# A change to a kernel

A Trainium2 kernel in raw Bass. Each change is traced through the code before it is run; then its result is given, and at the end why.

## The inputs

From the reference program:

~~~python
kernel_name = 'mk_seq_postln_d2_jaxref_r8_0e98e3'
~~~

The reference program's inputs, by name, type and shape:

~~~text
L0_attn_x: float32 [8, 256, 256]
L0_attn_w_qkv: float32 [256, 768]
L0_attn_w_out: float32 [256, 256]
L0_attn_ln_scale: float32 [16]
L0_attn_ln_bias: float32 [16]
L0_ffn_w_gate: float32 [1024, 256]
L0_ffn_w_up: float32 [1024, 256]
L0_ffn_w_down: float32 [256, 1024]
L1_attn_wq: float32 [256, 256]
L1_attn_wk: float32 [256, 256]
L1_attn_wv: float32 [256, 256]
L1_attn_wo: float32 [256, 256]
L1_attn_rel_pos: float32 [127, 8]
L1_ffn_router_w: float32 [8, 256]
L1_ffn_w_gate: float32 [8, 256, 176]
L1_ffn_w_up: float32 [8, 256, 176]
L1_ffn_w_down: float32 [8, 176, 256]
L1_ffn_sw_gate: float32 [256, 704]
L1_ffn_sw_up: float32 [256, 704]
L1_ffn_sw_down: float32 [704, 256]
L1_ffn_shared_gate_w: float32 [256]
~~~

## The kernel

This version passes the check below. Parts that the changes do not touch are left out, as marked.

~~~python
from contextlib import ExitStack
import concourse.bass as bass
from concourse import mybir
ALU = mybir.AluOpType
ACT = mybir.ActivationFunctionType
F32 = mybir.dt.float32
F32R = mybir.dt.float32r
AX_X = mybir.AxisListType.X
P = 128
T = 2048
E = 256
S = 256
KT = E // P
EPS = 1e-5
ROWS = 2 * S
# ... lines 16 to 18 left out
H2, D2 = 32, 8
MAXPOS = 64
TABLE = 2 * MAXPOS - 1
F1 = 1024
NEXP, IE, SI = 8, 176, 704
TILES1 = F1 // P
TILES3 = -(-(NEXP * IE + SI) // P)
UNIT = 2 * KT * P + E
GATES = NEXP + 1
QSCALE = -float(D2) ** -0.5
def program(nc, x, rope, ln, aw0, wu1, aw2, rel, wu3, router, sel, out):
    with ExitStack() as ctx:
        def sem(name):
            return ctx.enter_context(nc.semaphore(name))
        def sb(name, width, dt=F32):
            return ctx.enter_context(nc.sbuf_tensor(name, [P, width], dt))
        def cut(buf, at, shape, parts=P):
            n = 1
            for s in shape:
                n *= s
            v = buf[0:parts, at:at + n]
            if len(shape) == 2:
                return v.rearrange("p (a b) -> p a b", a=shape[0])
            if len(shape) == 3:
                return v.rearrange("p (a b c) -> p a b c", a=shape[0], b=shape[1])
            if len(shape) == 4:
                return v.rearrange("p (a b c d) -> p a b c d", a=shape[0], b=shape[1], c=shape[2])
            return v
        x1 = nc.dram_tensor("x1", [T, E], F32, kind="Internal").ap()
        x2 = nc.dram_tensor("x2", [T, E], F32, kind="Internal").ap()
        x3 = nc.dram_tensor("x3", [T, E], F32, kind="Internal").ap()
        ediag = nc.dram_tensor("ediag", [1, ROWS], F32, kind="Internal").ap()
        with nc.sbuf_tensor("before", [P, (TILES3 - 3) * 2 * UNIT], F32), nc.sbuf_tensor(
                "ring", [P, 4 * UNIT], F32) as ring:
            pass
        WU = ctx.enter_context(nc.sbuf_tensor("WU", [P, TILES3, 2, UNIT], F32R))
        AW = ctx.enter_context(nc.sbuf_tensor("AW", [P, 2, KT, 1024], F32R))
        RT = sb("RT", 9216, F32R)
        G = sb("G", 11392)
        wraw = sb("wraw", UNIT)
        small = sb("small", 704)
        ident = sb("ident", P)
        nb = sb("nb", 2 * S)
        lnt = sb("lnt", 2 * D0)
        ropet = sb("ropet", 2 * 16)
        routh = sb("routh", KT * GATES, F32R)
# ... lines 65 to 76 stand in the diff
        KS = RT[:, 6144:8192]
        XT_a = [cut(RT, 8192 + 512 * h, [KT, S]) for h in range(2)]
        spare = WU[:, TILES3 - 1].rearrange("p a n -> p (a n)")
        CT_a = [spare[:, 512 * h:512 * (h + 1)].rearrange("p (k t) -> p k t", k=KT) for h in range(2)]
        xt_in_f = cut(G, 0, [4, E])
        xr_f = cut(G, 1024, [4, E])
        xo_f = cut(G, 2048, [4, E])
        sg = cut(G, 3072, [2, 512])
        tt = cut(G, 4096, [3, 512])
        hf = cut(G, 5632, [3, 512])
# ... lines 87 to 94 stand in the diff
        minus_half = small[:, 56:120]
        hsum = small[:, 120:184]
        hvar = small[:, 184:248]
# ... lines 98 to 108 left out
        iterations = {0: 8, 1: 4, 2: 8, 3: 4}
        x_in = {0: x, 1: x1, 2: x2, 3: x3}
# ... lines 111 to 114 left out
            return ring[:, 768 * (p % 4):768 * (p % 4 + 1)].rearrange("p (h c) -> p h c", h=2)
        def prob(h):
# ... lines 117 to 127 stand in the diff
        B_QK = {0: (4, 7), 2: (6, 7)}
        B_CT = {0: 5, 2: 7}
        B_Y = {0: 5, 2: 6}
        C_BANKS = {0: (5, 6), 2: (7, 6, 7, 6)}
# ... lines 132 to 135 left out
        xt_loaded = sems("xt_loaded")
        xr_loaded = sems("xr_loaded")
        xt_turned = sems("xt_turned")
        xt_hi = sems("xt_hi")
        xt_ready = sems("xt_ready")
        y_ready = sems("y_ready", (0, 2))
# ... lines 142 to 146 left out
        stored = sems("stored")
        out_step = sems("out_step")
        qk_ready = sems("qk_ready", (0, 2))
        v_ready = sems("v_ready", (0, 2))
        split_hi = sems("split_hi", (0, 2))
        split_ready = sems("split_ready", (0, 2))
        v_staged = sems("v_staged", (0, 2))
        vp_ready = sems("vp_ready", (0, 2))
        heads_turned = sems("heads_turned", (0, 2))
        heads_q = sems("heads_q", (0, 2))
        heads_k = sems("heads_k", (0, 2))
# ... lines 158 to 168 left out
        hid_hi = sems("hid_hi", (1, 3))
        hid_ready = sems("hid_ready", (1, 3))
# ... lines 171 to 182 stand in the diff
        PIECES = 4
        PARTS = {0: 0, 1: PIECES * TILES1, 2: PIECES * TILES1 + iterations[1]}
        LOADS = {0: 0, 1: TILES1, 2: TILES1 + iterations[1]}
        IN_STEPS = 13
        ROUTE_STEPS = 10
        OUT_STEPS = {0: 4, 1: 3, 2: 6, 3: 3}
        def taken(eng, i, h):
            if h % 2:
                eng.wait_ge(probT_odd, H2 // 2 * i + (h + 1) // 2)
            else:
                eng.wait_ge(probT_even, H2 // 2 * i + h // 2 + 1)
        blk = ctx.enter_context(nc.Block())
        def apart(eng):
            eng.sem_inc(passed, 1)
        def passes(eng, n, body):
            body(0, True, 2)
            with eng.Fori(1, n - 2) as i:
# ... lines 200 to 207 stand in the diff
            return pe.matmul(o, ll, rh, start=False, stop=stop, skip_group_check=True)
        @blk.sync
        def _(sp):
            def rows(ap, i, nt):
                return ap[bass.ts(i, nt * P), :].rearrange("(t p) e -> p t e", p=P)
            sp.dma_start(WORK[:, 0:2048], aw0.rearrange("p k n -> p (k n)")).then_inc(aw0_raw, 16)
# ... lines 214 to 219 stand in the diff
                x_turned_in = xt_in_a if nt == 2 else xt_in_f
                x_added = xr_a if nt == 2 else xr_f
# ... lines 222 to 243 stand in the diff
                def weights(i):
                    if f == 0:
                        sp.wait_ge(raw_free, i + 1)
                        apart(sp)
                        sp.dma_start(wraw[:], wu1[bass.ts(i, 1), :, :].rearrange("a p n -> p (a n)")).then_inc(raw_ready, 16)
                    if f == 1:
                        sp.wait_ge(raw_free, LOADS[1] + i + 1)
                        apart(sp)
                        sp.dma_start(wraw[:, 0:512], aw2[:, bass.ts(i, 512)]).then_inc(raw_ready, 16)
# ... lines 253 to 263 left out
                def store(i):
                    sp.wait_ge(xo_ready[f], i + 1)
                    apart(sp)
                    sp.dma_start(rows(x_out[f], i, nt), normed).then_inc(stored[f], 16)
                def add_next(i):
                    sp.dma_start(x_added, rows(x_in[f], i, nt)).then_inc(xr_loaded[f], 16)
                turn_next(0)
                weights(0)
                with sp.Fori(1, n - 2 if nt == 2 else n - 1) as i:
                    turn_next(i)
                    weights(i)
                    store(i - 1)
# ... lines 276 to 281 stand in the diff
                    sp.wait_ge(raw_free, LOADS[2] + TILES3)
                    sp.dma_start(wraw[:], wu3[TILES3 - 1]).then_inc(raw_ready, 16)
                store(n - 1)
            sp.wait_ge(stored[3], 16 * iterations[3] + 16)
# ... lines 286 to 291 stand in the diff
                    for t in range(2):
                        m = pe.transpose(ps[:, B_XT, S * k + P * t:S * k + P * (t + 1)],
                                         xt_in_a[:, t, P * k:P * (k + 1)], ident[:])
                m.then_inc(xt_turned[f], 1)
            def qk(f, b, t):
                tok = slice(P * t, P * (t + 1))
                for k in range(KT):
                    m = product3(pe, ps[:, B_QK[f][t], :], XT_a[0][:, k, tok], XT_a[1][:, k, tok],
                                 AW[:, 0, k, 0:512], AW[:, 1, k, 0:512], k == 0, k == KT - 1)
                m.then_inc(qk_ready[f], 1)
            def v(f, b):
                for t in range(2):
                    tok = slice(P * t, P * (t + 1))
                    for k in range(KT):
                        m = product3(pe, ps[:, B_V, S * t:S * (t + 1)], XT_a[0][:, k, tok], XT_a[1][:, k, tok],
                                     AW[:, 0, k, 512:768], AW[:, 1, k, 512:768], k == 0, k == KT - 1)
                m.then_inc(v_ready[f], 1)
            def heads_out(f, b, n):
                pe.wait_ge(heads_q[f], 4 * b + n)
                pe.wait_ge(heads_k[f], 4 * b + n)
            def heads(f, b, n):
                for src, bank, out in ((QS, B_QT, heads_q[f]), (KS, B_KT, heads_k[f])):
                    w = src.bitcast(F32).rearrange("p (t g c) -> p t g c", t=2, g=8)
                    if n:
                        pe.wait_ge(out, 4 * b + n)
                    for g in range(2):
                        for t in range(2):
                            m = pe.transpose(ps[:, bank, S * g + P * t:S * g + P * (t + 1)],
                                             w[:, t, 2 * n + g, :], ident[:])
                    m.then_inc(heads_turned[f], 1)
# ... lines 322 to 347 left out
            def phase0():
# ... lines 349 to 422 left out
                pe.wait_ge(xt_ready[0], 1)
                for t in range(2):
                    qk(0, 0, t)
# ... lines 426 to 431 stand in the diff
                heads(0, 0, 0)
                qk(0, 1, 0)
                heads(0, 0, 1)
# ... lines 435 to 437 left out
                mix(n - 1, H0 // 4 - 1, False, 0)
                for c in range(2):
# ... lines 440 to 457 stand in the diff
                    r = slice(32 * j, 32 * j + 32)
                    if h % 8 == 0:
                        heads_out(2, i, h // 8 + 1)
                    if h >= 2 or not first:
                        pe.wait_ge(biased_ready, H2 * i + h - 1)
# ... lines 463 to 490 left out
                def one(i, first, left):
                    for h in range(H2):
# ... lines 493 to 523 left out
                        if left:
                            if h == 21:
                                qk(2, i + 1, 1)
                            if h == 25:
                                pe.wait_ge(split_ready[2], 4 * (i + 1) + 4)
                                v(2, i + 1)
                            if h == 27:
                                pe.wait_ge(v_staged[2], i + 2)
                                if not first:
                                    pe.wait_ge(out_step[2], OUT_STEPS[2] * (i - 1) + 5)
                                heads(2, i + 1, 0)
# ... lines 535 to 551 stand in the diff
                mix(n - 1, H2 // 4 - 1, False)
                for c in range(4):
# ... lines 554 to 560 stand in the diff
                        pe.wait_ge(prod_ready[f], tiles * i + j - 1)
                    for n, ready in enumerate((gate_ready[f], up_ready[f])):
# ... lines 563 to 569 stand in the diff
                            logits_turned(i)
                        if j == 1:
# ... lines 572 to 577 left out
                              ).then_inc(wcol_ready, 1)
                def down(i, j):
# ... lines 580 to 586 stand in the diff
                        m = product3(pe, ps[:, t // 2, E * (t % 2):E * (t % 2 + 1)], hh[:, tok], hl[:, tok],
                                     wd[0], wd[1], j == 0 and t % 2 == 0, j == tiles - 1)
                    m.then_inc(down_done[f], 1)
                def router_logits(i):
# ... lines 591 to 597 stand in the diff
                    m.then_inc(lgT_turned, 1)
                def logits_turned(i):
# ... lines 600 to 605 left out
                def router_columns(i):
# ... lines 607 to 609 left out
                    m.then_inc(cwT_turned, 1)
                    pe.wait_ge(cwT_ready, i + 1)
                def x_turn(b, k):
                    if k == 0:
                        pe.wait_ge(xt_loaded[f], 16 * b + 16)
# ... lines 615 to 620 stand in the diff
                        router_logits(i)
                    gate_up(i, 0)
                    gate_up(i, 1)
                    for j in range(2, tiles):
                        if j == tiles - 1 and f == 3:
# ... lines 626 to 643 stand in the diff
            phase2()
            pe.wait_ge(split_w, PARTS[2] + TILES3 - 1)
# ... lines 646 to 648 left out
        def _(act):
            def halves(bank):
                return ps[:, bank, :].rearrange("p (k t) -> p k t", k=2)
            def x_hi(f, b):
                act.wait_ge(xt_turned[f], b + 1)
                act.copy(XT_a[0], halves(B_XT)).then_inc(xt_hi[f], 1)
            def q_heads(f, b, n):
                act.wait_ge(heads_turned[f], 8 * b + 2 * n + 1)
# ... lines 657 to 669 stand in the diff
            def phase0():
                act.wait_ge(half_ready, 2)
                act.wait_ge(aw0_raw, 16)
                act.copy(AW[:, 0], WORK[:, 0:2048].rearrange("p (k n) -> p k n", k=KT)).then_inc(aw0_hi, 1)
# ... lines 674 to 680 left out
                def hi_parts(b):
                    act.wait_ge(in_step, IN_STEPS * b + 13)
                    n5 = SQ.rearrange("p (t w h d) -> p t w h d", t=2, w=2, h=H0)
                    for w, (dst, places) in enumerate(((QS, (0, 2)), (KS, (0, 1)))):
                        d5 = dst.rearrange("p (t h s d) -> p t h s d", t=2, h=H0, s=4)
                        for s in places:
                            act.copy(d5[:, :, :, s, :], n5[:, :, w]).then_inc(split_hi[0], 1)
# ... lines 688 to 743 left out
                    turned_heads(0, q)
                passes(act, n, one)
# ... lines 746 to 752 stand in the diff
                    act.wait_ge(biased_ready, H2 * i + h + 1)
# ... lines 754 to 758 left out
                def take(i, h, first):
                    act.wait_ge(probT_turned, H2 * i + h + 1)
# ... lines 761 to 773 stand in the diff
                        if h % 2 and (h > 2 or not first):
# ... lines 775 to 783 left out
                        if left:
                            if h in (18, 22):
                                hi_parts(i + 1, (h - 18) // 4)
                            if h == 26:
# ... lines 788 to 811 stand in the diff
                        act.copy(lgT, ps[0:GATES, 6, :]).then_inc(lgT_ready, 1)
# ... lines 813 to 817 left out
                    def hidden_hi(j):
# ... lines 819 to 825 stand in the diff
                        act.copy(CWT, ps[0:2 * GATES, 6, :]).then_inc(cwT_ready, 1)
# ... lines 827 to 833 stand in the diff
                x_hi(0, 0)
                x_hi(0, 1)
# ... lines 836 to 842 stand in the diff
            feed_forward(3, TILES3)
        @blk.vector
        def _(dve):
            def halves(bank):
                return ps[:, bank, :].rearrange("p (k t) -> p k t", k=2)
# ... lines 848 to 852 left out
            def add(f, b, nt, xr, banks):
# ... lines 854 to 872 left out
            def x_lo(f, b):
                dve.wait_ge(xt_hi[f], b + 1)
                dve.tensor_tensor(XT_a[1], halves(B_XT), XT_a[0].bitcast(F32), ALU.subtract).then_inc(xt_ready[f], 1)
            def context(f, b, n, d):
                nb = len(C_BANKS[f])
                dve.wait_ge(c_turned[f], nb * b + n + 1)
# ... lines 879 to 881 left out
                t, part = divmod(n, nb // 2)
                o = ctx_a[:, t, 16 * d * part:16 * d * (part + 1)].rearrange("p (h c) -> p h c", h=16)
                dve.tensor_tensor(o, v[:, :, 0:d], r.to_broadcast([P, 16, d]), ALU.mult).then_inc(ctx_done[f], 1)
# ... lines 885 to 891 stand in the diff
                dve.wait_ge(aw0_ready, 1)
                dve.wait_ge(consts, 32)
                n = iterations[0]
# ... lines 895 to 898 left out
                def rope_half(b, t):
# ... lines 900 to 902 left out
                    src = ps[:, B_QK[0][t], :].rearrange("p (h s e) -> p h s e", s=2, e=8)
# ... lines 904 to 927 left out
                def lo_parts(b):
                    n5 = SQ.rearrange("p (t w h d) -> p t w h d", t=2, w=2, h=H0)
                    for w, (dst, places) in enumerate(((QS, (1, 3)), (KS, (2, 3)))):
                        d5 = dst.rearrange("p (t h s d) -> p t h s d", t=2, h=H0, s=4)
                        dve.wait_ge(split_hi[0], 4 * b + 2 * w + 2)
                        for s in places:
                            dve.tensor_tensor(d5[:, :, :, s, :], n5[:, :, w], d5[:, :, :, 0, :].bitcast(F32), ALU.subtract
                                              ).then_inc(split_ready[0], 1)
# ... lines 936 to 940 left out
                def one(i, first, left):
# ... lines 942 to 962 left out
                    if not first:
                        dve.wait_ge(y_ready[0], i)
# ... lines 965 to 970 left out
                x_lo(0, 0)
                for t in range(2):
# ... lines 973 to 978 stand in the diff
                rope_half(1, 0)
# ... lines 980 to 982 left out
                context_lo(0, n - 1)
# ... lines 984 to 1020 stand in the diff
                        dve.wait_ge(probT_turned, H2 * i + h - 3)
# ... lines 1022 to 1027 left out
                def take(i, h, first):
                    dve.wait_ge(probT_turned, H2 * i + h + 1)
# ... lines 1030 to 1035 left out
                def one(i, first, left):
                    for h in range(H2):
# ... lines 1038 to 1048 left out
                        if not first:
# ... lines 1050 to 1053 left out
                            if h == 22:
                                dve.wait_ge(y_ready[2], i)
                                add(2, i - 1, 2, xr_a, (B_Y[2],))
                            if h == 24:
# ... lines 1058 to 1071 stand in the diff
                for c in range(4):
                    context(2, n - 1, c, D2)
                context_lo(2, n - 1)
# ... lines 1075 to 1081 stand in the diff
                    dve.tensor_tensor(routl[:], router_raw, routh[:].bitcast(F32), ALU.subtract).then_inc(rsel_ready, 1)
# ... lines 1083 to 1089 stand in the diff
                        route(i)
                    def product(j):
# ... lines 1092 to 1094 left out
                        if f == 1:
                            dve.tensor_tensor(h, up, s, ALU.mult).then_inc(prod_ready[f], 1)
                        else:
                            dve.tensor_tensor(tt[:, j % 3, :], up, s, ALU.mult).then_inc(prod_u, 1)
                            dve.wait_ge(prod_u, tiles * i + j + 1)
                            dve.wait_ge(wcol_ready, tiles * i + j + 1)
# ... lines 1101 to 1107 stand in the diff
                        norm(f, i - 1, 4, xr_f, xo_f)
# ... lines 1109 to 1115 stand in the diff
                    dve.wait_ge(down_done[f], tiles * i + tiles)
                    add(f, i, 4, xr_f, (0, 1))
                x_lo(0, 0)
# ... lines 1119 to 1125 stand in the diff
                step(route_step, ROUTE_STEPS * i + 1, dve.tensor_reduce(den, raw[:, :, 0:NEXP], AX_X, ALU.max))
                dve.tensor_tensor(lg[:, :, 0:NEXP], raw[:, :, 0:NEXP], den.unsqueeze(2).to_broadcast([P, 4, NEXP]), ALU.subtract)
                dve.tensor_scalar(lg[:, :, NEXP:GATES], raw[:, :, NEXP:GATES], -1.0, None, ALU.mult).then_inc(lg_ready, 1)
# ... lines 1129 to 1152 left out
        def _(pool):
# ... lines 1154 to 1157 left out
            pool.affine_select(out=ident[:], in_=ident[:], compare_op=ALU.not_equal, fill=1.0, base=0,
                               pattern=[[-1, P]], channel_multiplier=1).then_inc(ident_ready, 1)
# ... lines 1160 to 1177 left out
            def layernorm_rstd(f, i, nt):
                pool.wait_ge(var_ready[f], i + 1)
                apart(pool)
                pool.tensor_scalar(rstd[:, 0:nt], mv[:, 0:nt, 1:2].rearrange("p t o -> p (t o)"), EPS, None, ALU.add
# ... lines 1182 to 1187 stand in the diff
            def one(i, first, left):
                wu = WU[:, bass.ts(i, 1), :, :]
                for p in range(H0 // 2):
                    pool.wait_ge(squared, H0 // 2 * i + p + 1)
                    apart(pool)
                    for block in (0, 2):
                        u = U(p)[:, :, P * block:P * (block + 1)]
                        m = pool.affine_select(out=u, in_=u, compare_op=ALU.is_ge, fill=0.0, base=0,
                                               pattern=[[0, 2], [1, P]], channel_multiplier=-1)
# ... lines 1197 to 1200 left out
                    raw, hi, lo = wraw[:, piece].unsqueeze(1), wu[:, :, 0, piece], wu[:, :, 1, piece]
# ... lines 1202 to 1205 left out
                    else:
                        split_lo_part(PIECES * i + p // 2, lo, hi, raw)
# ... lines 1208 to 1238 stand in the diff
    from concourse.bass_utils import run_bass_kernel_spmd
    a = {k: np.asarray(v) for k, v in inputs.items()}
    def by_partition(w):
        return np.ascontiguousarray(w.reshape(KT, P, -1).transpose(1, 0, 2))
    def units(gate, up, down, tiles):
# ... lines 1244 to 1249 left out
        rows = np.zeros((tiles * P, E), np.float32)
# ... lines 1251 to 1285 left out
~~~

## The check

Each version is built for the chip and then run in the instruction-level simulator with its race detector on. The run must end, and the outputs must be finite and agree with the reference within bounds. A version can fail by a data race, a semaphore race, a deadlock, NaN or inf, wrong values, a read of memory that it has not written, or a refusal by the build. The simulator fills memory that was never written with NaN and refuses most reads of bytes that still belong to an earlier tile.

## Change 1, to the kernel above

~~~diff
--- before.py
+++ after.py
@@ -65,12 +65,12 @@
         routl = sb("routl", KT * GATES, F32R)
         ps = ctx.enter_context(nc.psum_tensor("ps", [P, NBANK, 512], F32))
         xt_in_a = cut(G, 0, [2, E])
-        xr_a = cut(G, 512, [2, E])
-        xo_a = cut(G, 1024, [2, E])
-        ctx_a = cut(G, 1536, [2, E])
-        OT = G[:, 2048:4096]
-        VP = G[:, 4096:4736]
-        WORK = G[:, 4736:11392]
+        xr_a = cut(G, 1024, [2, E])
+        xo_a = cut(G, 1536, [2, E])
+        ctx_a = cut(G, 2048, [2, E])
+        OT = G[:, 2560:4608]
+        VP = G[:, 4608:5248]
+        WORK = G[:, 5248:11392]
         QT = cut(RT, 0, [8, S])
         KTT = cut(RT, 2048, [8, S])
         QS = RT[:, 4096:6144]
@@ -87,8 +87,9 @@
         lgT = G[0:GATES, 7168:7680]
         sel_raw = G[0:2 * GATES, 7680:7680 + TILES3 * P]
         router_raw = G[:, 9856:9856 + KT * GATES]
-        XT_f = [cut(RT, 1024 * h, [KT, 512]) for h in range(2)]
-        HT = cut(RT, 2048, [3, 2, 512])
+        hidden = {1: WU[:, TILES1 + 1:TILES1 + 5].rearrange("p u a n -> p (u a n)"), 3: RT[:]}
+        XT_f = {f: [cut(v, 1024 * h, [KT, 512]) for h in range(2)] for f, v in hidden.items()}
+        HT = {f: cut(v, 2048, [3, 2, 512]) for f, v in hidden.items()}
         stats = cut(small, 0, [4, 6])
         mv = cut(small, 32, [4, 2])
         rstd = cut(small, 48, [4])
@@ -117,11 +118,14 @@
             return WORK[:, 512 * (h % 4):512 * (h % 4 + 1)].rearrange("p (t k) -> p t k", t=2)
         def probT(h):
             return WORK[:, 2048 + 512 * (h % 8):2048 + 512 * (h % 8 + 1)].rearrange("p (t k) -> p t k", t=2)
+        diagonals = WORK[0:1, 2048:2048 + ROWS]
+        skewed_bias = WORK[:, 2560:3072]
+        flip = G[:, 2048:2048 + P]
         SELW = AW[0:2 * GATES].rearrange("p a b c -> p (a b c)")[:, 0:TILES3 * P]
         CWT = AW[0:2 * GATES].rearrange("p a b c -> p (a b c)")[:, TILES3 * P:TILES3 * P + 512]
         ROT, SQ, CEN = (WORK[:, 3072 + 1024 * n:4096 + 1024 * n] for n in range(3))
         ROT2 = SQ
-        VS = {0: nb[:], 2: WORK[:, 6144:6656]}
+        VS = G[:, 512:1024]
         def v_and_one(f):
             return VP.rearrange("p (t c) -> p t c", t=2)
         B_XT, B_V, B_QT, B_KT = 6, 7, 7, 6
@@ -171,12 +175,12 @@
         down_done = sems("down_done", (1, 3))
         names = ("in_step route_step rope_added cen_squared head_std squared masked quartic_even quartic_odd mixed0 biased_ready prob_ready probT_turned "
                  "probT_odd probT_even mixed2 wcol_ready prod_u lgT_turned lgT_ready lg_turned lg_ready ex_ready cw_ready "
-                 "cwT_turned cwT_ready ident_ready half_ready consts aw0_raw aw0_hi aw0_ready phase_done vp_ones "
+                 "cwT_turned cwT_ready ident_ready half_ready consts aw0_raw aw0_hi aw0_ready vp_ones "
                  "rel_loaded rel_mean rel_neg diag_row diag_ready diag_stored skewed flip_zero flip_ready bias_turned "
                  "bias_ready rsel_loaded rsel_hi rsel_ready raw_ready raw_free split_w_hi split_w passed").split()
         (in_step, route_step, rope_added, cen_squared, head_std, squared, masked, quartic_even, quartic_odd, mixed0, biased_ready, prob_ready, probT_turned,
          probT_odd, probT_even, mixed2, wcol_ready, prod_u, lgT_turned, lgT_ready, lg_turned, lg_ready, ex_ready, cw_ready,
-         cwT_turned, cwT_ready, ident_ready, half_ready, consts, aw0_raw, aw0_hi, aw0_ready, phase_done, vp_ones,
+         cwT_turned, cwT_ready, ident_ready, half_ready, consts, aw0_raw, aw0_hi, aw0_ready, vp_ones,
          rel_loaded, rel_mean, rel_neg, diag_row, diag_ready, diag_stored, skewed, flip_zero, flip_ready, bias_turned,
          bias_ready, rsel_loaded, rsel_hi, rsel_ready, raw_ready, raw_free, split_w_hi, split_w, passed) = (
             sem(n) for n in names)
@@ -200,8 +204,6 @@
                 body(i, False, 2)
             body(n - 2, False, 1)
             body(n - 1, False, 0)
-        def leave(eng):
-            eng.drain().then_inc(phase_done, 1)
         def product3(pe, o, lh, ll, rh, rl, start, stop):
             pe.matmul(o, lh, rh, start=start, stop=False, skip_group_check=True)
             pe.matmul(o, lh, rl, start=False, stop=False, skip_group_check=True)
@@ -214,6 +216,7 @@
             sp.dma_start(ropet[:], rope.rearrange("p a b -> p (a b)")).then_inc(consts, 16)
             sp.dma_start(lnt[:], ln.rearrange("p a b -> p (a b)")).then_inc(consts, 16)
             sp.sem_inc(raw_free, 1)
+            n_att = iterations[2]
             for f in range(4):
                 nt = 2 if f in (0, 2) else 4
                 n = iterations[f]
@@ -222,22 +225,23 @@
                 normed = xo_a if nt == 2 else xo_f
                 turns = 1 if nt == 2 else KT
                 if f:
-                    sp.wait_ge(phase_done, 4 * f)
                     sp.wait_ge(stored[f - 1], 16 * iterations[f - 1] + 16)
                 if f == 3:
+                    sp.wait_ge(mixed2, H2 // 4 * n_att)
                     sp.dma_start(router_raw, router.rearrange("p k n -> p (k n)")).then_inc(rsel_loaded, 16)
                     sp.dma_start(sel_raw, sel).then_inc(rsel_loaded, 16)
-                sp.dma_start(x_turned_in, rows(x_in[f], 0, nt)).then_inc(xt_loaded[f], 16)
+                if f == 0:
+                    sp.dma_start(x_turned_in, rows(x_in[f], 0, nt)).then_inc(xt_loaded[f], 16)
                 sp.dma_start(x_added, rows(x_in[f], 0, nt)).then_inc(xr_loaded[f], 16)
                 sp.sem_inc(stored[f], 16)
-                if f == 2:
+                if f == 0:
                     sp.dma_start(small[0:TABLE, 0:D2], rel).then_inc(rel_loaded, 16)
                     sp.wait_ge(diag_ready, 1)
-                    sp.dma_start(ediag, WORK[0:1, 0:ROWS]).then_inc(diag_stored, 16)
+                    sp.dma_start(ediag, diagonals).then_inc(diag_stored, 16)
                     sp.wait_ge(diag_stored, 16)
                     for t in range(2):
                         skew = bass.AP(ediag.tensor, S - P * (t + 1), [[1, P], [1, S]])
-                        sp.dma_start(WORK[:, 512 + S * t:512 + S * (t + 1)], skew).then_inc(skewed, 16)
+                        sp.dma_start(skewed_bias[:, S * t:S * (t + 1)], skew).then_inc(skewed, 16)
                 if nt == 2:
                     sp.wait_ge(xt_turned[f], 1)
                     sp.dma_start(x_turned_in, rows(x_in[f], 1, nt)).then_inc(xt_loaded[f], 16)
@@ -276,6 +280,13 @@
                     add_next(i)
                 for i in (range(n - 2, n) if nt == 2 else range(n - 1, n)):
                     weights(i)
+                    if i == n - 1 and f < 3:
+                        sp.wait_ge(xt_turned[f], turns * n)
+                        sp.wait_ge(stored[f], 16 * 2 if f == 1 else 16 * 3)
+                        if nt == 2:
+                            sp.wait_ge(vp_ready[f], n)
+                        sp.dma_start(xt_in_a if f == 1 else xt_in_f, rows(x_in[f + 1], 0, 2 if f == 1 else 4)
+                                     ).then_inc(xt_loaded[f + 1], 16)
                     store(i - 1)
                     add_next(i)
                 if f == 2:
@@ -286,6 +297,9 @@
         @blk.tensor
         def _(pe):
             pe.wait_ge(ident_ready, 2)
+            pe.wait_ge(rel_neg, 1)
+            pe.matmul(ps[0:1, 0, 0:TABLE], small[0:TABLE, 16:17], ident[0:TABLE, 0:TABLE],
+                      start=True, stop=True).then_inc(diag_row, 1)
             def x_turn(f, b):
                 pe.wait_ge(xt_loaded[f], 16 * b + 16)
                 for k in range(KT):
@@ -426,6 +440,10 @@
                 pe.wait_ge(in_step, 6)
                 v(0, 0)
                 x_turn(0, 1)
+                pe.wait_ge(skewed, 32)
+                pe.wait_ge(flip_ready, 1)
+                pe.matmul(ps[:, 1, :], flip, skewed_bias, start=True, stop=True).then_inc(bias_turned, 1)
+                pe.wait_ge(bias_ready, 1)
                 pe.wait_ge(v_staged[0], 1)
                 pe.wait_ge(xt_ready[0], 2)
                 pe.wait_ge(split_ready[0], 4)
@@ -440,18 +458,7 @@
                     c_turn(0, n - 1, c, 4)
                 ct_turn(0, n - 1)
                 project(0, n - 1)
-                leave(pe)
             def phase2():
-                pe.wait_ge(rel_neg, 1)
-                pe.matmul(ps[0:1, 0, 0:TABLE], small[0:TABLE, 16:17], ident[0:TABLE, 0:TABLE],
-                          start=True, stop=True).then_inc(diag_row, 1)
-                pe.wait_ge(skewed, 32)
-                pe.wait_ge(flip_ready, 1)
-                pe.matmul(ps[:, 1, :], WORK[:, 1024:1024 + P], WORK[:, 512:1024], start=True, stop=True
-                          ).then_inc(bias_turned, 1)
-                pe.wait_ge(split_w, PARTS[2])
-                pe.wait_ge(vp_ones, 2)
-                pe.wait_ge(bias_ready, 1)
                 n = iterations[2]
                 def scores(i, h, first):
                     j, g = h % 4, h // 4
@@ -535,17 +542,6 @@
                             if h in (29, 31):
                                 heads_out(2, i + 1, (h - 27) // 2)
                                 heads(2, i + 1, (h - 27) // 2)
-                x_turn(2, 0)
-                pe.wait_ge(xt_ready[2], 1)
-                for t in range(2):
-                    qk(2, 0, t)
-                pe.wait_ge(split_ready[2], 4)
-                v(2, 0)
-                pe.wait_ge(v_staged[2], 1)
-                for q in range(3):
-                    if q:
-                        heads_out(2, 0, q)
-                    heads(2, 0, q)
                 passes(pe, n, one)
                 for h in (H2 - 2, H2 - 1):
                     turn(n - 1, h, False)
@@ -554,7 +550,7 @@
                     c_turn(2, n - 1, c, 8)
                 ct_turn(2, n - 1)
                 project(2, n - 1)
-                leave(pe)
+            x_turn_attention = x_turn
             def feed_forward(f, tiles):
                 def gate_up(i, j):
                     if j >= 2:
@@ -563,7 +559,7 @@
                         for k in range(KT):
                             c = slice((n * KT + k) * P, (n * KT + k + 1) * P)
                             m = product3(pe, ps[:, 2 + 2 * (j % 2) + n, :], WU[:, j, 0, c], WU[:, j, 1, c],
-                                         XT_f[0][:, k, :], XT_f[1][:, k, :], k == 0, k == KT - 1)
+                                         XT_f[f][0][:, k, :], XT_f[f][1][:, k, :], k == 0, k == KT - 1)
                         m.then_inc(ready, 1)
                     if f == 3:
                         if j == 0:
@@ -580,7 +576,7 @@
                     pe.wait_ge(hid_ready[f], tiles * i + j + 1)
                     if j == 0:
                         pe.wait_ge(z_done[f], i + 1)
-                    hh, hl = HT[:, j % 3, 0, :], HT[:, j % 3, 1, :]
+                    hh, hl = HT[f][:, j % 3, 0, :], HT[f][:, j % 3, 1, :]
                     wd = [WU[:, j, h, 2 * KT * P:UNIT] for h in range(2)]
                     for t in range(4):
                         tok = slice(P * t, P * (t + 1))
@@ -591,7 +587,7 @@
                     n = 0
                     for k in range(KT):
                         for a in (routh, routl):
-                            for b in XT_f:
+                            for b in XT_f[f]:
                                 m = pe.matmul(ps[0:GATES, 6, :], a[:, GATES * k:GATES * (k + 1)], b[:, k, :],
                                               start=n == 0, stop=n == 4 * KT - 1, skip_group_check=True)
                                 n += 1
@@ -615,6 +611,23 @@
                     for t in range(4):
                         m = pe.transpose(ps[:, 6 + k, P * t:P * (t + 1)], xt_in_f[:, t, P * k:P * (k + 1)], ident[:])
                     m.then_inc(xt_turned[f], 1)
+                def start_attention(j):
+                    if j == 2:
+                        pe.wait_ge(split_w, PARTS[2])
+                        x_turn_attention(2, 0)
+                    if j == 3:
+                        pe.wait_ge(xt_ready[2], 1)
+                        qk(2, 0, 0)
+                    if j == 4:
+                        qk(2, 0, 1)
+                    if j == 5:
+                        pe.wait_ge(split_ready[2], 4)
+                        v(2, 0)
+                    if j == 6:
+                        pe.wait_ge(v_staged[2], 1)
+                        heads(2, 0, 0)
+                    if j == 7:
+                        heads(2, 0, 1)
                 def one(i, last):
                     pe.wait_ge(xt_ready[f], KT * i + KT)
                     if f == 3:
@@ -626,18 +639,21 @@
                             pe.wait_ge(split_w, PARTS[2] + TILES3)
                         gate_up(i, j)
                         down(i, j - 2)
+                        if f == 1 and last:
+                            start_attention(j)
                     for k in range(KT):
                         if not last:
                             if f == 3:
                                 pe.wait_ge(prod_ready[f], tiles * i + tiles - 1 + k)
                             x_turn(i + 1, k)
                         down(i, tiles - 2 + k)
+                    if f == 1 and last:
+                        heads(2, 0, 2)
                 x_turn(0, 0)
                 x_turn(0, 1)
                 with pe.Fori(0, iterations[f] - 1) as i:
                     one(i, False)
                 one(iterations[f] - 1, True)
-                leave(pe)
             phase0()
             pe.wait_ge(split_w, PARTS[1])
             feed_forward(1, TILES1)
@@ -657,13 +673,21 @@
                 act.copy(QT[:, 2 * n:2 * n + 2, :], halves(B_QT)).then_inc(heads_q[f], 1)
             def stage_v(f, b):
                 act.wait_ge(v_ready[f], b + 1)
-                act.copy(VS[f], ps[:, B_V, :]).then_inc(v_staged[f], 1)
+                act.copy(VS, ps[:, B_V, :]).then_inc(v_staged[f], 1)
             def place_v(f, b, first, h, d):
                 act.wait_ge(v_staged[f], b + 1)
+                act.wait_ge(vp_ones, f // 2 + 1)
                 if not first:
                     act.wait_ge(mixed0 if f == 0 else mixed2, h // 4 * b)
                 o = v_and_one(f)[:, :, 0:h * (d + 1)].rearrange("p t (h c) -> p t h c", h=h)
-                act.copy(o[:, :, :, 0:d], VS[f].rearrange("p (t h d) -> p t h d", t=2, h=h)).then_inc(vp_ready[f], 1)
+                act.copy(o[:, :, :, 0:d], VS.rearrange("p (t h d) -> p t h d", t=2, h=h)).then_inc(vp_ready[f], 1)
+            def hi_parts(b, t):
+                act.wait_ge(qk_ready[2], 2 * b + t + 1)
+                src = ps[:, B_QK[2][t], :].rearrange("p (w h d) -> p w h d", w=2, h=H2)
+                for w, (dst, places) in enumerate(((QS, (0, 2)), (KS, (0, 1)))):
+                    d5 = dst.rearrange("p (t h s d) -> p t h s d", t=2, h=H2, s=4)
+                    for s in places:
+                        act.mul(d5[:, t, :, s, :], src[:, w], QSCALE if w == 0 else 1.0).then_inc(split_hi[2], 1)
             def context_hi(f, b):
                 act.wait_ge(ct_turned[f], b + 1)
                 act.copy(CT_a[0], halves(B_CT[f])).then_inc(ct_hi[f], 1)
@@ -746,7 +770,6 @@
                 quartic(n - 1, H0 // 2 - 1, False)
                 outputs(n - 1, 1)
                 context_hi(0, n - 1)
-                leave(act)
             def phase2():
                 n = iterations[2]
                 def exponential(i, h, first):
@@ -761,13 +784,6 @@
                     if h >= 8 or not first:
                         act.wait_ge(mixed2, H2 // 4 * i + (h - 8) // 4 + 1)
                     act.copy(probT(h), halves(2 + h % 2)).then_inc(probT_odd, 1)
-                def hi_parts(b, t):
-                    act.wait_ge(qk_ready[2], 2 * b + t + 1)
-                    src = ps[:, B_QK[2][t], :].rearrange("p (w h d) -> p w h d", w=2, h=H2)
-                    for w, (dst, places) in enumerate(((QS, (0, 2)), (KS, (0, 1)))):
-                        d5 = dst.rearrange("p (t h s d) -> p t h s d", t=2, h=H2, s=4)
-                        for s in places:
-                            act.mul(d5[:, t, :, s, :], src[:, w], QSCALE if w == 0 else 1.0).then_inc(split_hi[2], 1)
                 def one(i, first, left):
                     for h in range(H2):
                         exponential(i, h, first)
@@ -788,24 +804,19 @@
                                 stage_v(2, i + 1)
                             if h in (28, 30, 31):
                                 q_heads(2, i + 1, (h - 27) // 2 if h < 31 else 2)
-                x_hi(2, 0)
-                for t in range(2):
-                    hi_parts(0, t)
-                stage_v(2, 0)
-                for q in range(3):
-                    q_heads(2, 0, q)
                 passes(act, n, one)
                 take(n - 1, H2 - 1, False)
                 context_hi(2, n - 1)
-                leave(act)
+            x_hi_attention = x_hi
             def feed_forward(f, tiles):
                 if f == 3:
+                    act.wait_ge(y_ready[2], iterations[2])
                     act.wait_ge(rsel_loaded, 32)
                     act.copy(SELW, sel_raw)
                     act.copy(routh[:], router_raw).then_inc(rsel_hi, 1)
                 def x_hi(b, k):
                     act.wait_ge(xt_turned[f], KT * b + k + 1)
-                    act.copy(XT_f[0][:, k, :], ps[:, 6 + k, :]).then_inc(xt_hi[f], 1)
+                    act.copy(XT_f[f][0][:, k, :], ps[:, 6 + k, :]).then_inc(xt_hi[f], 1)
                 def one(i, last):
                     if f == 3:
                         act.wait_ge(lgT_turned, i + 1)
@@ -819,7 +830,16 @@
                         act.wait_ge(prod_ready[f], tiles * i + j + 1)
                         if j >= 3:
                             act.wait_ge(down_done[f], tiles * i + j - 2)
-                        act.copy(HT[:, j % 3, 0, :], hf[:, j % 3, :]).then_inc(hid_hi[f], 1)
+                        act.copy(HT[f][:, j % 3, 0, :], hf[:, j % 3, :]).then_inc(hid_hi[f], 1)
+                    def start_attention(j):
+                        if j == 3:
+                            x_hi_attention(2, 0)
+                        if j in (4, 5):
+                            hi_parts(0, j - 4)
+                        if j == 6:
+                            stage_v(2, 0)
+                        if j == 7:
+                            q_heads(2, 0, 0)
                     silu(0)
                     if f == 3:
                         act.wait_ge(cwT_turned, i + 1)
@@ -827,7 +847,12 @@
                     for j in range(1, tiles):
                         silu(j)
                         hidden_hi(j - 1)
+                        if f == 1 and last:
+                            start_attention(j)
                     hidden_hi(tiles - 1)
+                    if f == 1 and last:
+                        q_heads(2, 0, 1)
+                        q_heads(2, 0, 2)
                     if not last:
                         x_hi(i + 1, 0)
                         x_hi(i + 1, 1)
@@ -836,7 +861,6 @@
                 with act.Fori(0, iterations[f] - 1) as i:
                     one(i, False)
                 one(iterations[f] - 1, True)
-                leave(act)
             phase0()
             feed_forward(1, TILES1)
             phase2()
@@ -885,7 +909,32 @@
             def context_lo(f, b):
                 dve.wait_ge(ct_hi[f], b + 1)
                 dve.tensor_tensor(CT_a[1], halves(B_CT[f]), CT_a[0].bitcast(F32), ALU.subtract).then_inc(ct_ready[f], 1)
+            x_lo_attention = x_lo
+            def lo_parts_2(b, t):
+                src = ps[:, B_QK[2][t], :].rearrange("p (w h d) -> p w h d", w=2, h=H2)
+                dve.wait_ge(split_hi[2], 8 * b + 4 * t + 4)
+                for w, (dst, places) in enumerate(((QS, (1, 3)), (KS, (2, 3)))):
+                    d5 = dst.rearrange("p (t h s d) -> p t h s d", t=2, h=H2, s=4)
+                    for s in places:
+                        m = dve.scalar_tensor_tensor(out=d5[:, t, :, s, :], in0=src[:, w],
+                                                     scalar=QSCALE if w == 0 else 1.0,
+                                                     in1=d5[:, t, :, 0, :].bitcast(F32), op0=ALU.mult, op1=ALU.subtract)
+                m.then_inc(split_ready[2], 2)
+            def k_heads(b, n):
+                dve.wait_ge(heads_turned[2], 8 * b + 2 * n + 2)
+                dve.tensor_copy(KTT[:, 2 * n:2 * n + 2, :], halves(B_KT)).then_inc(heads_k[2], 1)
             def phase0():
+                dve.wait_ge(rel_loaded, 16)
+                dve.tensor_reduce(small[0:TABLE, 15:16], small[0:TABLE, 0:D2], AX_X, ALU.add).then_inc(rel_mean, 1)
+                dve.wait_ge(rel_mean, 1)
+                dve.tensor_scalar(small[0:TABLE, 16:17], small[0:TABLE, 15:16], -1.0 / D2, None, ALU.mult
+                                  ).then_inc(rel_neg, 1)
+                dve.wait_ge(diag_row, 1)
+                lo = S - MAXPOS
+                dve.tensor_copy(diagonals[:, lo:lo + TABLE], ps[0:1, 0, 0:TABLE])
+                dve.tensor_copy(diagonals[:, 0:lo], ps[0:1, 0, 0:1].to_broadcast([1, lo]))
+                dve.tensor_copy(diagonals[:, lo + TABLE:ROWS], ps[0:1, 0, TABLE - 1:TABLE].to_broadcast([1, ROWS - lo - TABLE])
+                                ).then_inc(diag_ready, 1)
                 dve.wait_ge(aw0_hi, 1)
                 raw = WORK[:, 0:2048].rearrange("p (k n) -> p k n", k=KT)
                 dve.tensor_tensor(AW[:, 1], raw, AW[:, 0].bitcast(F32), ALU.subtract).then_inc(aw0_ready, 1)
@@ -973,6 +1022,8 @@
                     rope_half(0, t)
                 centre(0)
                 x_lo(0, 1)
+                dve.wait_ge(bias_turned, 1)
+                dve.tensor_copy(nb[:], ps[:, 1, :]).then_inc(bias_ready, 1)
                 variance(0)
                 scaled(0)
                 lo_parts(0)
@@ -984,37 +1035,9 @@
                 dve.wait_ge(y_ready[0], n)
                 add(0, n - 1, 2, xr_a, (B_Y[0],))
                 norm(0, n - 1, 2, xr_a, xo_a)
-                leave(dve)
             def phase2():
-                dve.wait_ge(rel_loaded, 16)
-                dve.tensor_reduce(small[0:TABLE, 15:16], small[0:TABLE, 0:D2], AX_X, ALU.add).then_inc(rel_mean, 1)
-                dve.wait_ge(rel_mean, 1)
-                dve.tensor_scalar(small[0:TABLE, 16:17], small[0:TABLE, 15:16], -1.0 / D2, None, ALU.mult
-                                  ).then_inc(rel_neg, 1)
-                dve.wait_ge(diag_row, 1)
-                lo = S - MAXPOS
-                dve.tensor_copy(WORK[0:1, lo:lo + TABLE], ps[0:1, 0, 0:TABLE])
-                dve.tensor_copy(WORK[0:1, 0:lo], ps[0:1, 0, 0:1].to_broadcast([1, lo]))
-                dve.tensor_copy(WORK[0:1, lo + TABLE:ROWS], ps[0:1, 0, TABLE - 1:TABLE].to_broadcast([1, ROWS - lo - TABLE])
-                                ).then_inc(diag_ready, 1)
-                dve.wait_ge(bias_turned, 1)
-                dve.tensor_copy(nb[:], ps[:, 1, :]).then_inc(bias_ready, 1)
-                dve.wait_ge(bias_ready, 1)
                 nbv = nb[:].rearrange("p (t k) -> p t k", t=2)
                 n = iterations[2]
-                def lo_parts(b, t):
-                    src = ps[:, B_QK[2][t], :].rearrange("p (w h d) -> p w h d", w=2, h=H2)
-                    dve.wait_ge(split_hi[2], 8 * b + 4 * t + 4)
-                    for w, (dst, places) in enumerate(((QS, (1, 3)), (KS, (2, 3)))):
-                        d5 = dst.rearrange("p (t h s d) -> p t h s d", t=2, h=H2, s=4)
-                        for s in places:
-                            m = dve.scalar_tensor_tensor(out=d5[:, t, :, s, :], in0=src[:, w],
-                                                         scalar=QSCALE if w == 0 else 1.0,
-                                                         in1=d5[:, t, :, 0, :].bitcast(F32), op0=ALU.mult, op1=ALU.subtract)
-                    m.then_inc(split_ready[2], 2)
-                def k_heads(b, n):
-                    dve.wait_ge(heads_turned[2], 8 * b + 2 * n + 2)
-                    dve.tensor_copy(KTT[:, 2 * n:2 * n + 2, :], halves(B_KT)).then_inc(heads_k[2], 1)
                 def least(i, h, first):
                     dve.wait_ge(score_ready[2], H2 * i + h + 1)
                     if h >= 4 or not first:
@@ -1058,14 +1081,9 @@
                                 norm(2, i - 1, 2, xr_a, xo_a)
                         if left:
                             if h in (19, 23):
-                                lo_parts(i + 1, (h - 19) // 4)
+                                lo_parts_2(i + 1, (h - 19) // 4)
                             if h in (28, 30, 31):
                                 k_heads(i + 1, (h - 27) // 2 if h < 31 else 2)
-                x_lo(2, 0)
-                for t in range(2):
-                    lo_parts(0, t)
-                for q in range(3):
-                    k_heads(0, q)
                 passes(dve, n, one)
                 take(n - 1, H2 - 2, False)
                 outputs(n - 1, 3)
@@ -1075,7 +1093,6 @@
                 dve.wait_ge(y_ready[2], n)
                 add(2, n - 1, 2, xr_a, (B_Y[2],))
                 norm(2, n - 1, 2, xr_a, xo_a)
-                leave(dve)
             def feed_forward(f, tiles):
                 if f == 3:
                     dve.wait_ge(rsel_hi, 1)
@@ -1083,7 +1100,7 @@
                 dve.sem_inc(z_done[f], 1)
                 def x_lo(b, k):
                     dve.wait_ge(xt_hi[f], KT * b + k + 1)
-                    dve.tensor_tensor(XT_f[1][:, k, :], ps[:, 6 + k, :], XT_f[0][:, k, :].bitcast(F32), ALU.subtract
+                    dve.tensor_tensor(XT_f[f][1][:, k, :], ps[:, 6 + k, :], XT_f[f][0][:, k, :].bitcast(F32), ALU.subtract
                                       ).then_inc(xt_ready[f], 1)
                 def one(i, first, left):
                     if f == 3:
@@ -1101,7 +1118,7 @@
                             dve.tensor_tensor(h, ps[:, 7 - j % 2, :], tt[:, j % 3, :], ALU.mult).then_inc(prod_ready[f], 1)
                     def hidden_lo(j):
                         dve.wait_ge(hid_hi[f], tiles * i + j + 1)
-                        dve.tensor_tensor(HT[:, j % 3, 1, :], hf[:, j % 3, :], HT[:, j % 3, 0, :].bitcast(F32),
+                        dve.tensor_tensor(HT[f][:, j % 3, 1, :], hf[:, j % 3, :], HT[f][:, j % 3, 0, :].bitcast(F32),
                                           ALU.subtract).then_inc(hid_ready[f], 1)
                     product(0)
                     if not first:
@@ -1109,7 +1126,17 @@
                     for j in range(1, tiles):
                         product(j)
                         hidden_lo(j - 1)
+                        if f == 1 and not left:
+                            if j == 3:
+                                x_lo_attention(2, 0)
+                            if j in (4, 5):
+                                lo_parts_2(0, j - 4)
+                            if j == 7:
+                                k_heads(0, 0)
                     hidden_lo(tiles - 1)
+                    if f == 1 and not left:
+                        k_heads(0, 1)
+                        k_heads(0, 2)
                     if left:
                         x_lo(i + 1, 0)
                         x_lo(i + 1, 1)
@@ -1119,7 +1146,6 @@
                 x_lo(0, 1)
                 passes(dve, iterations[f], one)
                 norm(f, iterations[f] - 1, 4, xr_f, xo_f)
-                leave(dve)
             def route(i):
                 dve.wait_ge(lg_turned, i + 1)
                 raw = ps[:, 7, 0:4 * GATES].rearrange("p (t g) -> p t g", t=4)
@@ -1182,6 +1208,10 @@
                                    ).then_inc(eps_added[f], 1)
                 pool.wait_ge(eps_added[f], i + 1)
                 pool.tensor_tensor(rstd[:, 0:nt], rstd[:, 0:nt], minus_half[:, 0:nt], ALU.pow).then_inc(rstd_ready[f], 1)
+            pool.memset(flip, 0.0).then_inc(flip_zero, 1)
+            pool.wait_ge(flip_zero, 1)
+            pool.affine_select(out=flip, in_=flip, compare_op=ALU.not_equal, fill=1.0, base=1 - P,
+                               pattern=[[1, P]], channel_multiplier=1).then_inc(flip_ready, 1)
             pool.wait_ge(half_ready, 2)
             ones()
             cols = UNIT // PIECES
@@ -1208,31 +1238,23 @@
                 free_raw(PIECES * (i + 1))
             passes(pool, iterations[0], one)
             layernorm_rstd(0, iterations[0] - 1, 2)
-            leave(pool)
-            pool.wait_ge(phase_done, 4)
+            pool.wait_ge(y_ready[0], iterations[0])
             aw = AW[:].rearrange("p a b c -> p a (b c)")
             with pool.Fori(0, iterations[1]) as i:
                 part = bass.ts(i, 512)
                 split(LOADS[1] + i, PARTS[1] + i, aw[:, 0, part], aw[:, 1, part], wraw[:, 0:512])
                 layernorm_rstd(1, i, 4)
-            leave(pool)
-            pool.wait_ge(phase_done, 8)
+            pool.wait_ge(hid_ready[1], TILES1 * iterations[1])
+            pool.wait_ge(down_done[1], TILES1 * iterations[1])
             ones()
-            flip = WORK[:, 1024:1024 + P]
-            pool.memset(flip, 0.0).then_inc(flip_zero, 1)
-            pool.wait_ge(flip_zero, 1)
-            pool.affine_select(out=flip, in_=flip, compare_op=ALU.not_equal, fill=1.0, base=1 - P,
-                               pattern=[[1, P]], channel_multiplier=1).then_inc(flip_ready, 1)
             with pool.Fori(0, iterations[2]) as i:
                 for k in range(2):
                     unit(LOADS[2] + 2 * i + k, PARTS[2] + 2 * i + k, 2 * i + k)
                 layernorm_rstd(2, i, 2)
-            leave(pool)
-            pool.wait_ge(phase_done, 12)
+            pool.wait_ge(y_ready[2], iterations[2])
             unit(LOADS[2] + TILES3 - 1, PARTS[2] + TILES3 - 1, TILES3 - 1)
             with pool.Fori(0, iterations[3]) as i:
                 layernorm_rstd(3, i, 4)
-            leave(pool)
 def kernel(**inputs):
     import numpy as np
     import concourse.bacc as bacc
~~~

### Trace

1. Hunks in order.
- The G layout moves: xr_a 1024:1536, xo_a 1536:2048, ctx_a 2048:2560, OT 2560:4608, VP 4608:5248, WORK 5248:11392. VS becomes G 512:1024.
- Phase 1's XT_f and HT move from RT to WU units 9 to 12.
- diagonals and skewed_bias are new names; flip moves from WORK to G.
- phase_done and every `leave` go away.
- SP prefetches the next phase's first x block. The bias work moves into phase 0.
- PE, ACT and DVE start attention block 0 inside phase 1's last iteration.
- Pool replaces its barriers with y_ready, hid_ready and down_done waits.

2. Do the new extents fit? WORK is 6144 wide and CEN ends at 3072+3*1024 = 6144. WU[:, 9:13] flattens to 4*2*768 = 6144 columns, and HT ends at 2048+3072 = 5120. The ring starts at unit 14. RT still holds 5120 for phase 3. All fit.

3. Bias set-up in phase 0. SP loads rel and waits diag_ready. DVE waits rel_loaded, gives rel_neg, and waits diag_row. PE waits ident_ready and rel_neg, then writes bank 0. DVE copies into WORK 2048:2560 and gives diag_ready. The aw0 staging is WORK 0:2048, so it is disjoint. flip lies at G 2048:2176; the PE read is closed by bias_turned, which DVE waits for before it goes on to any context write. nb is no longer VS, and PE waits bias_ready. There is no cycle, and each byte is written before it is read.

4. Prefetch into phase 1. The target is G 0:1024, that is xt_in_a plus VS. SP waits xt_turned[0] >= 8, vp_ready[0] >= 8 and stored[0] >= 48. 48 is the seed 16 plus two stores, so 512 rows of x1 are there. For f == 1, 32 means one store of 512 rows, and only 256 are read. The sources are ready.

5. Phase 0 to 1 in PSUM. DVE reads bank 5 in `add(0, n - 1, ...)` while PE goes on. PE's x_turn writes banks 6 and 7, whose readers finished before ct_turn. gate_up(0,1) writes banks 4 and 5, but `pe.wait_ge(xt_ready[f], KT * i + KT)` needs DVE's x_lo, issued after add and norm on an in-order queue. This is ordered.

6. Deadlock in the last trip of phase 1 (i = 3)? PE at j=2 waits split_w 36. Pool's fourth split follows layernorm 2, and DVE issues norm 2 after product(0), which needs only gate_up(3,0). At j=3 PE waits xt_ready[2] 1: ACT does silu(3), hidden_hi(2), x_hi, and DVE follows with x_lo. At j=5 split_ready reaches 2+2 = 4. At j=6 v_staged is 1. At j=7 heads_q and heads_k are 1. After down(7), heads(2,0,2) waits for 2 and 2. DVE issues hidden_lo(7) before its last k_heads. Nothing cycles. Banks 6 and 7 are free of gate_up (2 to 5) and down (0, 1).

7. Phase 2 to 3. project(2, n-1) writes bank 6, DVE's add reads it, and x_turn(0,0) writes bank 6 after only xt_loaded[3] and split_w 52. Is anything between? Lines 646 to 648 are left out. No printed PE line waits rsel_ready, though router_logits needs routl, so a wait could stand there and would follow DVE's norm. This stays open.

8. Phase 1 to 2 in PSUM. In the last trip DVE does hidden_lo(7), k_heads(0,1), k_heads(0,2), then `dve.wait_ge(down_done[f], tiles * i + tiles)` and `add(f, i, 4, xr_f, (0, 1))`, reading banks 0 and 1. PE, once heads(2,0,2) is issued, enters phase2 and scores(0,0). Its printed waits are heads_out(2,0,1), met by k_heads(0,0), and biased_ready only for `h >= 2 or not first`. The waits on the old phase's end and bias_ready are gone from this place. So scores for h = 0 and 1 can run while DVE adds. The score bank is in a left-out line. Banks 2 and 3 hold turned probabilities, and 6 and 7 hold the rest, so scores lie in 0/1 or 4/5. If 0/1, PE writes what DVE is reading; the Trainium skill's PSUM page calls that a collision error.

9. Phase 1 to 2 in SBUF: xo_f is G 2048:3072. DVE's norm(1, 3) fills it after add, gives xo_ready, and SP issues `store(n - 1)`, a DMA that reads all of G 2048:3072. Who writes there next? OT begins at G 2560, so OT[:, 0:512] is exactly the second half of xo_f, and ctx_a is its first quarter.
- DVE in-order execution does not order the DMA read before DVE's later writes.
- Only SP waits `stored[1]` at 16*4+16 = 80, at the top of f = 2. After that it issues the xr_a load, then the block 1 load of xt_in_a.
- Block 0's x, q, k, v and heads no longer need any of SP's phase 2 DMAs, since xt_loaded[2] = 16 came from the prefetch.
- The consumers of later loads are add (xr_loaded[2]), which comes at h = 22 of the next block, and x_turn(2,1), needed for block 1's qk and v; the first OT writes come from block 0's early head groups.
Before the change, PE's phase 2 x_turn waited for a DMA issued after `stored[f - 1]`, so all OT writes followed the store. That chain is cut.

10. Could something printed restore it? outputs is unchanged. OUT_STEPS and out_step are unchanged too. Pool's new waits, hid_ready[1] 32 and down_done[1] 32, precede norm(1,3), so ones does not carry the last store's count. layernorm_rstd(1,3) on Pool precedes ones, but that still lies before the store. Nothing printed orders the store's read before the first OT write. The Trainium skill's DMA page says data is known moved only when the full semaphore increment arrives, and no writer of OT sees that increment.

11. Remaining places. Pool's unit writes over WU 9 to 12 follow down_done 32. ones writes G 4608:5248, which phase 1's hf (5632 up) and sg (to 4096) do not touch. AW rewriting waits y_ready[0] = 8. The SELW copy waits y_ready[2] = 8. The router loads wait mixed2 = 64. These close.

12. Weighing: the build and the semaphore chains appear sound. Two unordered pairs remain at the phase 1 to 2 border: the last x2 store reading G 2560:3072 against the first OT writes, and possibly DVE's add on banks 0/1 against PE's first scores. Either is reported as a data race before any value is compared. Hidden lines in scores or outputs leave some doubt. The forecast is a data race.

Verdict before the run: it fails with a data race (chance of passing: 17 in 100).

### Result

The version failed with a data race.

~~~text
PsumBankConflict: PSUM bank conflict (core 0): DVE READ(ps) and the earlier PE WRITE(ps) both use PSUM bank 0, partitions 0-31, and nothing orders them: the earlier instruction is PE instruction #2040 and engine DVE is only synchronized with PE instructions through #2038.
Prior Instruction I-1741 :  PE Matmult out=[dt.float32@ps_set+256:[[4096, 128], [1, 256]]] in=[dt.float32r@RT_set+2048:[[9216, 32], [1, 256]], dt.float32r@RT_set+128:[[9216, 32], [1, 128]]] start_tensor_calc=True stop_tensor_calc=True tile_size=(32, 128) tile_position=(0, 0)  update:S[score_ready2]++1
Current Instruction I-7009 : DVE TensorTensor wait:S[xr_loaded1]>=64 out=[dt.float32@G_set+1024:[[11392, 128], [1, 512]]] in=[dt.float32@ps_set:[[4096, 128], [1, 512]], dt.float32@G_set+1024:[[11392, 128], [1, 512]]] op=AluOpType.add  update:S[out_step1]++1
~~~

## Trying a fix

Step 8 found it: I-1741, PE #2040 updating `score_ready2`, is an early score in `ps` bank 0; I-7009 is DVE's `add` updating `out_step1`, synchronized only through #2038. A PE wait for the last `stored[1]` also closes step 9; `stored[2]` guards step 7.

~~~diff
--- before.py
+++ after.py
@@ -461,4 +461,5 @@
             def phase2():
                 n = iterations[2]
+                pe.wait_ge(stored[1], 16 * iterations[1] + 16)
                 def scores(i, h, first):
                     j, g = h % 4, h // 4
@@ -660,4 +661,5 @@
             phase2()
             pe.wait_ge(split_w, PARTS[2] + TILES3 - 1)
+            pe.wait_ge(stored[2], 16 * iterations[2] + 16)
             pe.wait_ge(rsel_ready, 1)
             feed_forward(3, TILES3)
~~~

The count 80 follows the last store, hence `norm` and `add`, so the scores and the `OT` writes they lead to come after both. The early block 0 work stays ahead of the wait. No cycle appears: `down(7)` and `heads(2, 0, 2)` are issued first, and SP needs nothing later from PE. The count 144 guards bank 6 before phase 3. Phase 2 and its exit have not yet been reached, so another hidden fault remains the main risk. Chance of passing: 80 in 100.

The patched version passed the check.

The run confirms the first wait as a cure, though it over-orders: the scores need the adds but also await `norm` and the store, giving up that overlap. Step 9's store race rests on left-out lines, and neither wait was tested alone. The forecast's "`stored[2]` guards step 7" names a wait that bank 6 did not need: the patch's diff prints `pe.wait_ge(rsel_ready, 1)` before `feed_forward(3, TILES3)`, and DVE gives `rsel_ready` after its last phase 2 `add`. The forecast's "Phase 2 and its exit have not yet been reached" is half false: #2040 was a phase 2 score. The patched version was not run on a chip.

## Why change 1 failed

The deciding rule is the check's: accesses by two engines to one bank and quadrant must be ordered. The Trainium skill's PSUM page gives such accesses, where they overlap in time, as a hardware collision in which a reader mostly gets wrong data. Before the change, SP waited `phase_done` 8 before loading block 0 of phase 2, and DVE gave `bias_ready` only after its phase 1 work. A chip would meet the fault if the two accesses overlap, or if PE writes the score before DVE reads the same columns.

The trace in hindsight. The forecast was right. Step 8 found the reported fault, though step 12 held it only as possible. Its score bank rested on a left-out line; the message settles it as bank 0.

Step 9 is false at "ctx_a is its first quarter": G 2048:2560 is 512 of `xo_f`'s 1024 columns, the first half. Its store race also rested on guesses about when OT is first written and when `x_turn(2, 1)` runs. Step 12's "Two unordered pairs remain" takes that race as settled. Step 10's "no writer of OT sees that increment" is unsupported: `x_turn(2, 1)` waits on a load that SP issues after `stored[1]`, and its place among the heads is left out.

The patched version orders the store before the scores, so its pass does not show whether that race existed. Step 7 left its border open, and its "after only xt_loaded[3] and split_w 52" is false: the wait for `rsel_ready` that it supposed is a context line of the patch's diff, so that border was already closed.

To carry over. When a phase barrier is removed so that work starts early, list each PSUM bank and quadrant that an engine still accesses in the old phase, and find the wait that orders any other engine's first access to it in the new phase.
